# A change to a kernel

A Trainium2 kernel in Tile. Each change is traced through the code before it is run; then its result is given, and at the end why.

## The inputs

From the reference program:

~~~python
kernel_name = 'mk_xattn_seq_d1_seqx_r2_d3dc25'
_drawn_inputs = setup_inputs
def setup_inputs(seed: int=0):
    np.random.seed(seed)
    _w = jnp.asarray
    def _rec_inputs():
        import jax
        import jax.numpy as jnp
        _rk = jax.random.key(seed)
        x = -0.0003929 + 0.9999 * jax.random.normal(jax.random.fold_in(_rk, 1), (8, 512, 1024), jnp.float32)
        _lenS = 512 - jax.random.randint(jax.random.fold_in(_rk, 7), (8,), 0, max(1, 512 // 4) + 1, jnp.int32)
        _lenS2 = 512 - jax.random.randint(jax.random.fold_in(_rk, 8), (8,), 0, max(1, 512 // 4) + 1, jnp.int32)
        _ctx_2048P = jax.random.normal(jax.random.fold_in(_rk, 11), (8, 16, 1024), jnp.float32)
        _ctx_2048c = jax.random.dirichlet(jax.random.fold_in(_rk, 511), 0.3 * jnp.ones((16,), jnp.float32), (8, 512))
        _ctx_2048t = jnp.einsum('bsk,bkd->bsd', _ctx_2048c, _ctx_2048P)
        _ctx_2048t = _ctx_2048t * jax.lax.rsqrt(jnp.mean(jnp.square(_ctx_2048t)) + 1e-12) * 0.953939
        ctx_2048 = 2.81802e-05 + 1.00001 * (_ctx_2048t + 0.3 * jax.random.normal(jax.random.fold_in(_rk, 611), (8, 512, 1024), jnp.float32))
        return (x, ctx_2048)
    x, ctx_2048 = _rec_inputs()
    def _L0_xattn_setup():
        import jax, jax.numpy as jnp
        import numpy as np
        B, C1, C2, N = (8, 512, 512, 1024)
        D = C2 // 8
        key = jax.random.key(seed)
        ks = jax.random.split(key, 8)
        s1 = 1.0 / np.sqrt(C1)
        s2 = 1.0 / np.sqrt(C2)
        return {'x1': jax.random.normal(ks[0], (B, C1, N), jnp.float32), 'x2': jax.random.normal(ks[1], (B, C2, N), jnp.float32), 'Wq': jax.random.uniform(ks[2], (D, C1), jnp.float32, -s1, s1), 'bq': jax.random.uniform(ks[3], (D,), jnp.float32, -s1, s1), 'Wk': jax.random.uniform(ks[4], (D, C2), jnp.float32, -s2, s2), 'bk': jax.random.uniform(ks[5], (D,), jnp.float32, -s2, s2), 'Wv': jax.random.uniform(ks[6], (C1, C2), jnp.float32, -s2, s2), 'bv': jax.random.uniform(ks[7], (C1,), jnp.float32, -s2, s2)}
    _L0_xattn_all = _L0_xattn_setup()
    _L0_xattn_in = {k: v for k, v in _L0_xattn_all.items() if k in ('Wq', 'bq', 'Wk', 'bk', 'Wv', 'bv')}
    del _L0_xattn_all
    return {'x': x, 'ctx_2048': ctx_2048, 'L0_xattn_Wq': _L0_xattn_in['Wq'], 'L0_xattn_bq': _L0_xattn_in['bq'], 'L0_xattn_Wk': _L0_xattn_in['Wk'], 'L0_xattn_bk': _L0_xattn_in['bk'], 'L0_xattn_Wv': _L0_xattn_in['Wv'], 'L0_xattn_bv': _L0_xattn_in['bv']}
def setup_inputs(seed=0):
    import zlib
    import numpy as np
    out = dict(_drawn_inputs(seed))
    spreads = {}
    factors = {'L0_xattn_bq': 2.746, 'L0_xattn_bk': 8.0}
    for name, (base, spread) in spreads.items():
        noise = np.random.default_rng([zlib.crc32(name.encode()), seed]).standard_normal(out[name].shape)
        drawn = base * np.exp(spread * noise) if base else spread * noise
        out[name] = jnp.asarray(drawn.astype(out[name].dtype))
    for name, factor in factors.items():
        out[name] = (out[name] * factor).astype(out[name].dtype)
    return out
~~~

## The kernel

This version passes the check below. Parts that the changes do not touch are left out, as marked.

~~~python
from contextlib import ExitStack
import concourse.bass as bass
import concourse.tile as tile
from concourse import mybir
from concourse.bass import ts
from concourse.bass_isa import ReduceOp
from concourse._compat import with_exitstack
F32 = mybir.dt.float32
AF = mybir.ActivationFunctionType
ALU = mybir.AluOpType
@with_exitstack
def kernel_body(
    ctx: ExitStack,
    tc: tile.TileContext,
    x1: bass.AP,
    x2: bass.AP,
    x2T: bass.AP,
    wqk: bass.AP,
    bqk: bass.AP,
    wvT: bass.AP,
    bv: bass.AP,
    out: bass.AP,
):
    nc = tc.nc
    P = 128
    B, C, N = x1.shape
    D = wqk.shape[3]
    CT = C // P
    H = 512
    MH = N // P // 2
    WARM = 12
    lo, hi = slice(0, D), slice(D, 2 * D)
    const = ctx.enter_context(tc.tile_pool(name="const", bufs=1))
    sb = ctx.enter_context(tc.tile_pool(name="sb", bufs=1))
    dram = ctx.enter_context(
        tc.tile_pool(name="dram", bufs=2, space=bass.MemoryType.DRAM)
    )
    ps_s = ctx.enter_context(
        tc.tile_pool(name="ps_s", bufs=4, space=bass.MemoryType.PSUM)
    )
    ps_a = ctx.enter_context(
        tc.tile_pool(name="ps_a", bufs=1, space=bass.MemoryType.PSUM)
    )
    wqk_sb = const.tile([P, 2, CT, D], F32, name="wqk_sb")
    bqk_sb = const.tile([P, 2], F32, name="bqk_sb")
    wq_sb, wk_sb = wqk_sb[:, 0], wqk_sb[:, 1]
    bq_sb, bk_sb = bqk_sb[:, 0:1], bqk_sb[:, 1:2]
    bv_sb = const.tile([P, CT], F32, name="bv_sb")
    w = {
        k: const.tile([P, 2, C // 2], F32, name=f"w_{k}")
        for k in ("11", "12", "21", "22", "S1", "S2", "S4")
    }
    def load_values():
        for r in range(2):
            for k in range(2):
                nc.sync.dma_start(w[f"{r + 1}{k + 1}"], wvT[r, k])
    def left_sums(a, *ks):
        for k in ks:
            if k == "S3":
                nc.vector.tensor_tensor(a["21"], a["11"], a["21"], ALU.subtract)
                a["S3"] = a["21"]
            elif k == "S4":
                nc.vector.tensor_tensor(a[k], a["12"], a["S2"], ALU.subtract)
            else:
                x, y = {"S1": ("21", "22"), "S2": ("11", "S1")}[k]
                nc.vector.tensor_tensor(a[k], a[x], a[y], ALU.subtract)
    def value_sums(*ks):
        for k in ks:
            out, x, y, op = {
                "S1": ("S1", "21", "22", ALU.add),
                "S2": ("S2", "S1", "11", ALU.subtract),
                "S3": ("21", "11", "21", ALU.subtract),
                "S4": ("S4", "12", "S2", ALU.subtract),
            }[k]
            nc.vector.tensor_tensor(w[out], w[x], w[y], op)
        w["S3"] = w["21"]
    class Batch:
        def __init__(self, b):
            self.b = b
            self.a, self.e, self.t, self.y, self.o = {}, {}, {}, {}, {}
            self.mx, self.top, self.den, self.few, self.rden, self.row = {}, {}, {}, {}, {}, {}
            self.tmp, self.bank = {}, {}
            self.inner = {}
            self.six = 2 <= b < B - 2
            self.one = b >= 1
            self.three = 1 <= b < B - 1
    def load_x(s, x):
        s.x = sb.tile([P, CT, N], F32, tag="x", name=f"x_{s.b}_{x.tensor.name}")
        for c in range(CT):
            nc.sync.dma_start(s.x[:, c, :], x[s.b, ts(c, P), :])
    def load_a(s, *ks):
        for k in ks:
            s.a[k] = sb.tile(
                [P, MH, C // 2], F32, tag=f"a{k}", name=f"a{k}_{s.b}", bufs=1 + (k[0] == "2")
            )
            nc.sync.dma_start(s.a[k], x2T[s.b, int(k[0]) - 1, int(k[1]) - 1])
    def sum_a(s, *ks):
        for k in ks:
            if k != "S3":
                s.a[k] = sb.tile([P, MH, C // 2], F32, tag=f"a{k}", name=f"a{k}_{s.b}")
        left_sums(s.a, *ks)
    def copied_s4(s):
        s.a["S4"] = sb.tile([P, MH, C // 2], F32, tag="aS4", name=f"aS4_{s.b}")
        nc.scalar.mul(s.a["S4"], s.a["S2"], -1.0)
    def add_s4(s):
        nc.gpsimd.dma_start(s.a["S4"], x2T[s.b, 0, 1], accum_op=ALU.add)
    def begin_s1(s):
        s.a["S1"] = sb.tile([P, MH, C // 2], F32, tag="aS1", name=f"aS1_{s.b}")
        nc.scalar.mul(s.a["S1"], s.a["22"], -1.0)
    def end_s1(s):
        nc.gpsimd.dma_start(s.a["S1"], x2T[s.b, 1, 0], accum_op=ALU.add)
    def negate(s, k):
        if k == "S2":
            s.a[k] = sb.tile([P, MH, C // 2], F32, tag="aS2", name=f"aS2_{s.b}")
        else:
            s.a[k] = s.a["21"]
        nc.scalar.mul(s.a[k], s.a["S1" if k == "S2" else "21"], -1.0)
    def add_11(s, k):
        nc.gpsimd.dma_start(s.a[k], x2T[s.b, 0, 0], accum_op=ALU.add)
    def project(s, nm, w_sb, bank=None):
        if bank:
            ps = ps_a.tile([P, H], F32, tag=bank, name=f"ps_{nm}_{s.b}")
        else:
            ps = ps_s.tile([P, H], F32, tag="s", name=f"ps_{nm}_{s.b}")
# ... lines 125 to 134 left out
    def queries(s, bank=None):
        ps = project(s, "q", wq_sb, bank)
        s.q = sb.tile([P, N], F32, tag="q", name=f"q_{s.b}", bufs=2)
        def evict():
            halves = ((0, lo, hi), (1, hi, lo))
            for h, r, o in halves:
                nc.scalar.activation(
                    s.q[r, ts(h, H)], ps[r, :], AF.Identity, bias=bq_sb[r, :]
                )
            for h, r, o in halves:
                nc.sync.dma_start(s.q[o, ts(h, H)], s.q[r, ts(h, H)])
        return evict
    def keys(s, bank=None):
        ps = project(s, "k", wk_sb, bank)
        s.k = sb.tile([P, H], F32, tag="k", name=f"k_{s.b}")
        nc.scalar.activation(s.k, ps, AF.Identity, bias=bk_sb)
    def scores(s, h, i, bank=None, parts=(slice(0, 512),)):
        if i == 0:
            s.e[h] = sb.tile([P, 2, MH, H], F32, tag=f"e{h}", name=f"e_{s.b}_{h}")
        e = s.e[h]
        name = f"{s.b}_{h}_{i}"
        ps = [
            ps_a.tile([P, H], F32, tag=f"{bank}{g}", name=f"ps_s{bank}{g}_{name}")
            if bank else ps_s.tile([P, H], F32, tag="s", name=f"ps_s{g}_{name}")
            for g in range(2)
        ]
        def score(n):
            for g, r in ((0, lo), (1, hi)):
                nc.tensor.matmul(
                    ps[g][:, n], s.k[r, ts(i, P)], s.q[r, ts(h, H)][:, n], start=True, stop=True
                )
        for n in parts:
            score(n)
        def copy(*halves):
            for g in halves or range(2):
                nc.scalar.copy(e[:, g, i, :], ps[g])
        copy.ps, copy.score = ps, score
        return copy
    def fold(s, h, i, kind, op):
        e = s.e[h]
        if i == 1:
            s.mx[h] = sb.tile([P, 2, H], F32, tag="fold", name=f"{kind}_{s.b}_{h}", bufs=2)
        f = s.mx[h]
        nc.vector.tensor_tensor(f, e[:, :, 0, :] if i == 1 else f, e[:, :, i, :], op)
    def folds(s, h, kind, op, to=MH):
        for i in range(1, to):
            fold(s, h, i, kind, op)
            yield
    def fold_halves(s, h, op):
        f = s.mx[h]
        nc.vector.tensor_tensor(f[:, 0, :], f[:, 0, :], f[:, 1, :], op)
    def highest(s, h, halves=True):
        if halves:
            fold_halves(s, h, ALU.max)
        s.top[h] = sb.tile([P, H], F32, tag="top", name=f"top_{s.b}_{h}", bufs=2)
        nc.gpsimd.partition_all_reduce(s.top[h], s.mx[h][:, 0, :], P, ReduceOp.max)
    def total(s, h):
        fold_halves(s, h, ALU.add)
        reduce_total(s, h)
    def sum_1(s):
        t = s.t["T3"]
        s.mx[1] = sb.tile([P, 2, H], F32, tag="fold", name=f"sum_{s.b}_1", bufs=2)
        nc.vector.tensor_tensor(s.mx[1], t[:, 0:2, :], t[:, 2:4, :], ALU.add)
        fold_halves(s, 1, ALU.add)
    def total_1(s):
        sum_1(s)
        reduce_total(s, 1)
    def reduce_total(s, h):
        s.den[h] = sb.tile([P, H], F32, tag="den", name=f"den_{s.b}_{h}", bufs=2)
        nc.gpsimd.partition_all_reduce(s.den[h], s.mx[h][:, 0, :], P, ReduceOp.add)
        s.few[h] = sb.tile([P, H // P], F32, tag="few", name=f"few_{s.b}_{h}", bufs=2)
        nc.gpsimd.dma_start(
            s.few[h], s.den[h][0:1, :].rearrange("o (p f) -> o p f", p=P)
        )
    def invert(s, h):
        nc.vector.reciprocal(s.few[h], s.few[h])
        s.row[h] = row = dram.tile([1, H], F32, tag="row", name=f"row_{s.b}_{h}")
        nc.gpsimd.dma_start(row.rearrange("o (p f) -> (o p) f", p=P), s.few[h])
    def spread(s, h):
        s.rden[h] = s.den[h]
        nc.gpsimd.dma_start(s.rden[h], s.row[h].broadcast_to([P, H]))
    def shares(s, h):
        invert(s, h)
        spread(s, h)
    def first_exponentials(s, g, i):
        e = s.e[0][:, g, i, :]
        nc.vector.tensor_tensor(e, e, s.top[0], ALU.subtract)
        nc.scalar.activation(e, e, AF.Exp)
    def lower(s, h, i):
        e = s.e[h][:, :, i, :]
        top = s.top[h].unsqueeze(1).to_broadcast([P, 2, H])
        nc.vector.tensor_tensor(e, e, top, ALU.subtract)
    def lowers(s, h, of, to):
        for i in range(of, to):
            lower(s, h, i)
            yield
    def exponential(s, h, i):
        e = s.e[h][:, :, i, :]
        nc.scalar.activation(e, e, AF.Exp)
    def exponentials(s, h, i):
        lower(s, h, i)
        exponential(s, h, i)
    def right_sums(t, k):
        x, y = {"T1": ("12", "11"), "T2": ("T1", "22"), "T3": ("22", "12")}[k]
        nc.vector.tensor_tensor(t[k], t[x], t[y], ALU.subtract if k == "T1" else ALU.add)
    def open_t(s):
        for n in ("T1", "T2"):
            s.t[n] = sb.tile([P, MH, H], F32, tag=f"e{n}", name=f"e{n}_{s.b}")
        e0, e1 = s.e[0], s.e[1]
        s.t |= {"11": e0[:, 0], "12": e1[:, 0], "21": e0[:, 1], "22": e1[:, 1]}
        s.t["T3"] = s.t["12"]
    def copy_t4(s, parts=(0, 2)):
        if parts[0] == 0:
            s.t["T4"] = sb.tile([P, MH, H], F32, tag="eT4", name=f"eT4_{s.b}")
        t4 = s.t["T4"]
        for i in parts:
            nc.scalar.mul(t4[:, i : i + 2, :], s.t["21"][:, i : i + 2, :], -1.0)
    def add_t4(s):
        t4 = s.t["T4"]
        for i in (0, 2):
            nc.gpsimd.dma_start(t4[:, i : i + 2, :], s.t["T2"][:, i : i + 2, :], accum_op=ALU.add)
    def sum_t3(s, i):
        t3 = s.t["T3"][:, i : i + 2, :]
        nc.gpsimd.dma_start(t3, s.t["22"][:, i : i + 2, :], accum_op=ALU.add)
    def copy_u6(s, j):
        if j == 0:
            s.tmp[6] = sb.tile([P, 2, H], F32, tag="u6", name=f"uy6_{s.b}")
        nc.scalar.copy(s.tmp[6][:, j, :], s.bank["a", j])
    def copy_u1(s, j):
        if j == 0:
            s.tmp[1] = sb.tile([P, 2, H], F32, tag="y22" if s.six else "yT1", name=f"uy1_{s.b}")
        nc.scalar.copy(s.tmp[1][:, j, :], s.bank["a", j])
    def sum_e(s, *ks):
        order = [(k, i) for i in (0, 2) for k in ks]
        for k, i in order if s.b == 0 else sorted(order):
            right_sums({n: v[:, i : i + 2, :] for n, v in s.t.items()}, k)
    def half_sums(s, part, *ks):
        for k in ks:
            right_sums({n: v[:, part, :] for n, v in s.t.items()}, k)
    def parts_6(s, k0):
        def part(j, k):
            nc.tensor.matmul(
                s.bank["a", j], s.a["S2"][:, k, ts(j, P)], s.t["T2"][:, k, :], start=False, stop=False, skip_group_check=True
            )
# ... lines 279 to 283 left out
        s.tmp[6] = sb.tile([P, 2, H], F32, tag="u6", name=f"uy6_{s.b}")
# ... lines 285 to 288 left out
    def keys_parts(s):
        ps = ps_s.tile([P, H], F32, tag="s", name=f"ps_k_{s.b}")
        s.k = sb.tile([P, H], F32, tag="k", name=f"k_{s.b}")
        def add(*tiles):
            for c in tiles:
                for h, r in ((0, lo), (1, hi)):
                    nc.tensor.matmul(
                        ps[r, :], wk_sb[:, c, :], s.x[:, c, ts(h, H)], start=(c == 0), stop=(c == CT - 1)
                    )
            if c == CT - 1:
                nc.scalar.activation(s.k, ps, AF.Identity, bias=bk_sb)
        return add
    def sum_y(s, k):
        y = s.y
        if k == "T2":
            for n in ("T1", "T2", "T4"):
                y[n] = sb.tile([P, 2, H], F32, tag=f"y{n}", name=f"y{n}_{s.b}")
            nc.vector.tensor_tensor(y["T2"], y["11"], y["T3"], ALU.add)
        else:
            nc.vector.tensor_tensor(y[k], y["22" if k == "T1" else "21"], y["T2"], ALU.subtract)
    HALVES = left, right = slice(0, H // 2), slice(H // 2, H)
    MULT = {
# ... lines 311 to 318 left out
    def o_bank(s, bank):
        return {"a": "c", "c": "a"}[bank] if s.b == B - 1 else bank
    def multiply(s, stage, i, left, right, n_k, hook=None, rows=range(2)):
# ... lines 322 to 327 left out
        for j in rows:
            if opens:
                s.bank[bank, j] = ps_a.tile(
# ... lines 331 to 342 left out
            if i in (1, 6, 5):
                if j == 0:
                    s.tmp[i] = sb.tile([P, 2, H], F32, tag=f"u{i}", name=f"u{stage}{i}_{s.b}")
# ... lines 346 to 348 left out
    def multiply_o1(s):
        for j in range(2):
            s.bank["p", j] = ps = ps_s.tile([P, H], F32, tag="s", name=f"ps_o1{j}_{s.b}")
            for k in range(2):
                nc.tensor.matmul(
                    ps, w["11"][:, k, ts(j, P)], s.y["11"][:, k, :], start=k == 0, stop=False, skip_group_check=True
                )
            s.bank["a", j] = a = ps_a.tile([P, H], F32, tag=f"a{j}", name=f"ps_oa{j}_{s.b}_1")
            nc.scalar.copy(a, ps)
    LEFT = (
# ... lines 359 to 362 left out
    )
    def weave(*streams):
        streams = list(streams)
        while streams:
            for stream in list(streams):
                if next(stream, "end") == "end":
                    streams.remove(stream)
    def singly(*operations):
        for operation in operations:
            operation()
            yield
    def in_turn(*streams):
        for stream in streams:
            yield from stream
    def left_stream(s, i, x, tag):
        v = {f"{p + 1}{q + 1}": x[:, ts(q, MH // 2), ts(p, P)] for p in range(2) for q in range(2)}
        sums = sb.tile([P, 4, MH // 2, P], F32, tag=tag, name=f"aI{i}_{s.b}")
        s.inner[i] = v
        for z, (k, x, y, op) in enumerate(LEFT):
            v[k] = sums[:, z]
            nc.vector.tensor_tensor(v[k], v[x], v[y], op)
            yield
    def inner_left(s, i, x, tag):
        weave(left_stream(s, i, x, tag))
    def right_stream(s, i, x, *tags):
        half = x.shape[1] // 2
        v = {f"{q + 1}{r + 1}": x[:, ts(q, half), ts(r, H // 2)] for q in range(2) for r in range(2)}
        last = 4 // len(tags)
        shape = [P, last, half, H // 2]
        sums = [sb.tile(shape, F32, tag=t, name=f"eI{i}{t}_{s.b}") for t in tags]
        both, t2, t4 = sums[0][:, 0:2], sums[-1][:, last - 2], sums[-1][:, last - 1]
        part = x.rearrange("p (q k) (r n) -> p q k r n", q=2, r=2)
        nc.vector.tensor_tensor(
            both, part[:, :, :, 1, :], part[:, 0].rearrange("p k r n -> p r k n"), ALU.subtract
        )
        s.inner[i, "t"] = v | {"T1": both[:, 0], "T3": both[:, 1], "T2": t2, "T4": t4}
        yield
        nc.vector.tensor_tensor(t2, both[:, 0], v["22"], ALU.subtract)
        yield
        nc.vector.tensor_tensor(t4, v["21"], t2, ALU.add)
        yield
    def inner_right(s, i, x, *tags):
        weave(right_stream(s, i, x, *tags))
    def inner_product(s, i, z, ps, opens, *copies):
        ka, kb, _, _ = MULT[z]
        n_k = s.inner[i][ka].shape[1]
        for k in range(n_k):
            nc.tensor.matmul(
                ps,
                s.inner[i][ka][:, k, :],
                s.inner[i, "t"][kb][:, k, :],
                start=opens and k == 0,
                stop=z in (2, 3, 4) and k == n_k - 1,
                skip_group_check=True,
            )
        for copy in copies:
            nc.scalar.copy(copy, ps)
    def inner_parts(s, i):
        ks = ("third", "chain") if i in ((1, 6, 7) if s.six else (2, 7)) else ("chain", "third")
        of = {k: ps_s.tile([P, H], F32, tag="s", name=f"ps_i{i}{k}_{s.b}")[:, left] for k in ks}
        return of["chain"], of["third"]
    def left_values(i, k):
        x = w[k]
        inner_w[i] = v = {f"{p + 1}{q + 1}": x[:, q : q + 1, ts(p, P)] for p in range(2) for q in range(2)}
        over = k == "11"
        sums = const.tile([P, 4 - over, 1, P], F32, name=f"w_I{k}")
        for z, (k, x, y, op) in enumerate(LEFT[1:] + LEFT[:1]):
            v[k] = v["21"] if over and z == 3 else sums[:, z]
            nc.vector.tensor_tensor(v[k], v[x], v[y], op)
            yield
    ORDER573 = (
        (5, 0), (5, 1), (7, 1), (7, 7), (3, 7), (3, 1), "hook0", (7, 6), (7, 2), (5, 2), (7, 5), (7, 4),
        (3, 6), (3, 2), (7, 3), "seven", (5, 3), (3, 4), (3, 5), (4, 0), (3, 3), "three", (4, 1), (4, 2), (4, 3),
    )
    def multiply_573(s, hook):
        s.inner["o7"], s.inner["o3"] = inner_w["o7"], inner_w["o3"]
        c = [ps_a.tile([P, H], F32, tag=f"c{j}", name=f"ps_oc{j}_{s.b}_7") for j in range(2)]
        chain, third = inner_parts(s, "o7")
        d = [ps_s.tile([P, H], F32, tag="s", name=f"ps_od{j}_{s.b}_3") for j in range(2)]
        for j in range(2):
            s.bank["c", j], s.bank["d", j] = c[j], d[j]
        v = sb.tile([P, 2, H], F32, tag="aI3", name=f"vo73_{s.b}")[:, 0]
        v7, v3, copy = v[:, left], v[:, right], nc.scalar.copy
        u5 = s.tmp[5] = sb.tile([P, 2, H], F32, tag="u5", name=f"uo5_{s.b}")
        u7 = s.tmp[7] = sb.tile([P, 2, H], F32, tag="r", name=f"uo7_{s.b}")
# ... lines 448 to 464 left out
        def complete(b1, v):
            b = b1.rearrange("p (a n) -> p a n", a=2)
            nc.vector.tensor_tensor(b, b, v.unsqueeze(1).to_broadcast([P, 2, H // 2]), ALU.add)
        for x in ORDER573:
            if x == "seven":
                complete(c[1], v7)
                copy(u7[:, 0, :], c[0])
                yield
            elif x == "three":
                copy(u7[:, 1, :], c[1])
                complete(d[1], v3)
                yield
            elif isinstance(x, str):
                hook(int(x[-1]))
            elif x[0] in (5, 4):
                i, jk = x
                j, k = divmod(jk, 2)
# ... lines 482 to 489 left out
                )
                if i == 5 and k == 1:
                    copy(u5[:, j, :], s.bank[bank, j])
            else:
# ... lines 494 to 498 left out
    def multiply_57(s, hook):
        s.inner["o7"] = inner_w["o7"]
        on, fresh = o_bank(s, "a"), o_bank(s, "c")
        bank = [ps_a.tile([P, H], F32, tag=f"{fresh}{j}", name=f"ps_o{fresh}{j}_{s.b}_7") for j in range(2)]
        s.bank[fresh, 0], s.bank[fresh, 1] = b0, b1 = bank
        chain, third = inner_parts(s, "o7")
        if s.one:
            v = sb.tile([P, H], F32, tag="top", name=f"vo7_{s.b}", bufs=2)[:, left]
        else:
            v = sb.tile([P, 2, H], F32, tag="aI3", name=f"vo7_{s.b}")[:, 0, left]
        s.tmp[5] = sb.tile([P, 2, H], F32, tag="u5", name=f"uo5_{s.b}")
        def plain(i, j, *ks):
            ps, (ka, kb) = s.bank[on, j], (("S1", "T1"), ("S4", "22"))[i == 3]
            for k in ks:
                nc.tensor.matmul(
                    ps,
                    w[ka][:, k, ts(j, P)],
                    s.y[kb][:, k, :],
                    start=False,
                    stop=i == 3 and k == 1,
                    skip_group_check=True,
                )
            if i == 5 and 1 in ks:
                nc.scalar.copy(s.tmp[5][:, j, :], ps)
        plain(5, 0, 0, 1)
        inner_product(s, "o7", 1, chain, True, b0[:, left])
        inner_product(s, "o7", 7, third, True, v)
        hook(0)
        plain(5, 1, 0)
        inner_product(s, "o7", 6, chain, False, b1[:, left])
        hook(1)
        inner_product(s, "o7", 2, b0[:, left], False)
        plain(5, 1, 1)
        inner_product(s, "o7", 5, chain, False, b0[:, right])
        inner_product(s, "o7", 4, b1[:, left], False)
        nc.scalar.copy(b1[:, right], chain)
        plain(3, 0, 0)
        inner_product(s, "o7", 3, b0[:, right], False)
        plain(3, 0, 1)
        plain(3, 1, 0, 1)
        def complete():
            b = b1.rearrange("p (a n) -> p a n", a=2)
            nc.vector.tensor_tensor(b, b, v.unsqueeze(1).to_broadcast([P, 2, H // 2]), ALU.add)
        return complete
    def multiply_seeded(s, i, v_tag, hooks={}, bank=None):
        bank = bank or MULT[i][2]
        def fresh(j):
            s.bank[bank, j] = ps = ps_a.tile(
                [P, H], F32, tag=f"{bank}{j}", name=f"ps_y{bank}{j}_{s.b}_{i}"
            )
            return ps
        b0 = fresh(0)
        chain, third = inner_parts(s, i)
        if v_tag == "top" or s.b == B - 1 and v_tag == "r":
            v = sb.tile([P, H], F32, tag="top", name=f"v{i}_{s.b}", bufs=2)[:, left]
        else:
            v = sb.tile([P, 2, H], F32, tag=v_tag, name=f"v{i}_{s.b}")[:, 0, left]
        seeded = s.six and i == 5
        if seeded:
            nc.scalar.copy(third, s.v6)
        def step(z, ps, opens, out=None, of=None):
            inner_product(s, i, z, ps, opens)
            if out is not None:
                nc.scalar.copy(out, of)
            if z in hooks:
                hooks[z]()
        step(1, chain, True, b0[:, left], chain)
        step(7, third, not seeded, v, third)
        if s.six and i == 6:
            s.v6 = v
        b1 = fresh(1)
        step(6, chain, False, b1[:, left], chain)
        step(2, b0[:, left], False)
        step(5, chain, False, b0[:, right], chain)
        step(4, b1[:, left], False, b1[:, right], chain)
        step(3, b0[:, right], False)
        def complete(b1=b1):
            b = b1.rearrange("p (a n) -> p a n", a=2)
            nc.vector.tensor_tensor(b, b, v.unsqueeze(1).to_broadcast([P, 2, H // 2]), ALU.add)
        return complete
# ... lines 579 to 590 left out
    def multiply_41(s):
        s.inner["o1"] = inner_w["o1"]
        last = s.b == B - 1
        *inner, four0, four1 = (
            ps_s.tile([P, H], F32, tag="s", name=f"ps_i4{k}_{s.b}")
# ... lines 596 to 598 left out
        c, a = (
            [ps_a.tile([P, H], F32, tag=f"{k}{j}", name=f"ps_o{k}{j}_{s.b}_1") for j in range(2)] for k in (to, grow)
# ... lines 601 to 603 left out
        if last:
            v = sb.tile([P, H], F32, tag="top", name=f"v41_{s.b}", bufs=2)
        else:
            v = sb.tile([P, 2, H], F32, tag="r", name=f"v41_{s.b}")[:, 0]
# ... lines 608 to 639 left out
        def complete(b1, v):
            b = b1.rearrange("p (a n) -> p a n", a=2)
            nc.vector.tensor_tensor(b, b, v.unsqueeze(1).to_broadcast([P, 2, H // 2]), ALU.add)
# ... lines 643 to 662 left out
        complete(four1, v4)
    def join_67(s):
        nc.vector.tensor_tensor(s.tmp[6], s.tmp[6], s.tmp[7], ALU.add)
    def copy_7(s, j):
        if j == 0:
            s.tmp[7] = sb.tile([P, 2, H], F32, tag="u1", name=f"uy7_{s.b}")
        nc.scalar.mul(s.tmp[7][:, j, :], s.bank["c", j], -1.0)
    def evict_t3(s):
        s.y["T3"] = y = sb.tile([P, 2, H], F32, tag="y12", name=f"yT3_{s.b}")
        for j in range(2):
            nc.vector.tensor_tensor(
                y[:, j, :], s.tmp[7][:, j, :], s.bank["c", j], ALU.subtract
            )
    def scale_y(s, *ks):
        for k in ks:
            rden = s.rden[k in ("T3", "22")].unsqueeze(1).to_broadcast([P, 2, H])
            nc.vector.tensor_tensor(s.y[k], s.y[k], rden, ALU.mult)
    RESULT = {"11": ("c", 1), "22": ("c", 5), "12": ("a", None), "21": ("c", 6)}
    def evict_y(s, k):
        bank, add = RESULT[k]
        if k == "21" and s.one:
            bank = "four"
        if k == "22":
            bank, add = "a", 6
        s.y[k] = y = sb.tile([P, 2, H], F32, tag=f"y{k}", name=f"y{k}_{s.b}")
        for j in (1, 0) if bank == "four" else range(2):
            if k == "21":
                nc.vector.tensor_tensor(y[:, j, :], s.tmp[add][:, j, :], s.bank[bank, j], ALU.subtract)
            else:
                nc.vector.tensor_tensor(y[:, j, :], s.bank[bank, j], s.tmp[add][:, j, :], ALU.add)
    def block(s, k, x):
        r, h = int(k[0]) - 1, int(k[1]) - 1
        return x[s.b, 2 * r * P : 2 * (r + 1) * P, ts(h, H)].rearrange("(t p) n -> p t n", p=P)
    def add_x1(s, k):
        nc.gpsimd.dma_start(s.tmp[RESULT[k][1]], block(s, k, x1), accum_op=ALU.add)
    def with_x1(s, k, j):
        r, h = int(k[0]) - 1, int(k[1]) - 1
        x = s.x[:, 2 * r + j, ts(h, H)]
        nc.vector.tensor_tensor(x, x, s.tmp[RESULT[k][1]][:, j, :], ALU.add)
    def evict_o(s, k, hook=None):
        bank, add = RESULT[k] if k != "11" else ("c" if s.one else "p", None)
        if bank != "p":
            bank = o_bank(s, bank)
        if s.three and k in ("12", "22"):
            bank, add = ("d", 5) if k == "12" else ("a", 7)
        r, h = int(k[0]) - 1, int(k[1]) - 1
        def bias(j):
            return bv_sb[:, 2 * r + j : 2 * r + j + 1]
        if s.b == B - 1:
            for j in range(2):
                o = s.x[:, 2 * r + j, ts(h, H)]
                nc.vector.scalar_tensor_tensor(o, s.bank[bank, j], bias(j), o, ALU.add, ALU.add)
                nc.sync.dma_start(out[s.b, ts(2 * r + j, P), ts(h, H)], o)
            return
        if add is None:
            o = sb.tile([P, 2, H], F32, tag="u1" if k == "11" else "r", name=f"r{k}_{s.b}")
            for j in range(2):
                nc.scalar.activation(o[:, j, :], s.bank[bank, j], AF.Identity, bias=bias(j))
                if hook:
                    hook(j)
        else:
            u = s.tmp[add]
            o = sb.tile([P, 2, H], F32, tag="y12", name=f"o{k}_{s.b}") if k == "21" else u
            for j in range(2):
                nc.vector.scalar_tensor_tensor(
                    o[:, j, :], s.bank[bank, j], bias(j), u[:, j, :], ALU.add, ALU.add
                )
        def leave():
            if k != "21":
                nc.gpsimd.dma_start(o, block(s, k, x1), accum_op=ALU.add)
            nc.sync.dma_start(block(s, k, out), o)
        if hook is None and k in ("12", "22"):
            return leave
        leave()
    def finish(s):
        bank = o_bank(s, "c")
        tiles = (
            (0, slice(0, H), s.bank[bank, 0], False),
            (1, left, ps_a.tile([P, H], F32, tag=f"{o_bank(s, 'a')}0", name="ps_last1"), True),
            (1, right, ps_s.tile([P, H], F32, tag="s", name="ps_last2"), True),
# ... lines 743 to 760 left out
    def add_tile(s, h, i):
        nc.gpsimd.dma_start(s.mx[h], s.e[h][:, :, i, :], accum_op=ALU.add)
    def copy_first(s, h):
        s.mx[h] = sb.tile([P, 2, H], F32, tag="fold", name=f"sum_{s.b}_{h}", bufs=2)
        nc.scalar.copy(s.mx[h], s.e[h][:, :, 0, :])
    def sums(s, h):
        for i in range(1, MH):
            fold(s, h, i, "sum", ALU.add)
        total(s, h)
    def head_queries(s, x_sb, h, n, bank=None):
        if bank:
            ps = ps_a.tile([P, H], F32, tag=bank, name=f"ps_q_{s.b}_{h}")
        else:
            ps = ps_s.tile([P, H], F32, tag="s", name=f"ps_q_{s.b}_{h}")
        def add(*tiles):
            for c in tiles:
                for r in (lo, hi):
                    nc.tensor.matmul(
                        ps[r, n], wq_sb[:, c, :], x_sb[:, c, ts(h, H)][:, n], start=(c == 0), stop=(c == CT - 1)
                    )
            if c == CT - 1:
                nc.scalar.activation(s.q[:, ts(h, H)][:, n], ps[:, n], AF.Identity, bias=bq_sb)
        return add
    def head_keys(s, n, bank):
        ps = ps_a.tile([P, H], F32, tag=bank, name=f"ps_k{bank}_{s.b}")
        def add(*tiles):
            for c in tiles:
                for h, r in ((0, lo), (1, hi)):
                    nc.tensor.matmul(
                        ps[r, n], wk_sb[:, c, :], s.x[:, c, ts(h, H)][:, n], start=(c == 0), stop=(c == CT - 1)
                    )
            if c == CT - 1:
                nc.scalar.activation(s.k[:, n], ps[:, n], AF.Identity, bias=bk_sb)
        return add
    def head(s):
        s.q = sb.tile([P, N], F32, tag="q", name=f"q_{s.b}", bufs=2)
        s.k = sb.tile([P, H], F32, tag="k", name=f"k_{s.b}")
        x1_sb = sb.tile([P, CT, N], F32, tag="x", name="x1_head")
        x2_sb = sb.tile([P, 2, MH, H], F32, tag="e1", name="x2_head")
# ... lines 800 to 804 left out
        warm = sb.tile([P, P], F32, tag="y22", name="warm")
        nc.vector.memset(warm, 0.0)
        ps = ps_a.tile([P, H], F32, tag="a0", name="ps_warm")
# ... lines 808 to 825 left out
        tiles = range(CT)
# ... lines 827 to 830 left out
        s.mx[0] = f = sb.tile([P, 2, H], F32, tag="fold", name=f"max_{s.b}_0", bufs=2)
# ... lines 832 to 867 left out
    def head_second(s, n):
        scores(s, 1, 3)()
        fold(s, 1, 2, "max", ALU.max)
        value_sums("S1", "S2")
        fold(s, 1, 3, "max", ALU.max)
        queries(n)()
        load_x(n, x2)
        highest(s, 1)
        sum_a(s, "S2")
        for i in range(MH - 1):
            exponentials(s, 1, i)
    def scores_and(n, h, i_bank, bank, project):
        for i in range(MH):
            scores(n, h, i, bank if i == i_bank else None)()
        return project()
    def nothing():
        pass
    def period(s, n, nn, nnn):
        late = s.b >= 1
        five = late and n is not None
        def first(i, rows=range(2)):
            multiply(s, "y", i, s.a, s.t, MH, rows=rows)
        def second(i):
            if i == 1:
                multiply_o1(s)
            else:
                multiply(s, "o", i, w, s.y, 2)
        def next_queries():
            evict = queries(nn, "c0")
            load_x(nn, x2)
            if late:
                return evict
            evict()
        def next_keys():
            keys(nn)
            if nnn:
                load_x(nnn, x1)
        def scores_0():
            then = scores_and(n, 0, 1, "c", next_queries if nn else nothing)
            if s.six:
                copy_u6(s, 0)
                copy_u6(s, 1)
                nc.gpsimd.dma_start(s.tmp[6], s.tmp[1], accum_op=ALU.add)
                add_t4(s)
                weave(folds(n, 0, "max", ALU.max), right_stream(s, 7, s.t["T3"], "yT1", "yT2"))
                highest(n, 0)
            elif s.b:
                weave(folds(n, 0, "max", ALU.max), right_stream(s, 7, s.t["T3"], "yT1", "yT2"))
                highest(n, 0)
            return then
        def add_exponential(i):
            exponential(n, 0, i)
            add_tile(n, 0, i)
        def while_11(j):
            if not five:
                if j:
                    early_s2()
            elif j == 0 and nn:
                add_exponential(3)
        def while_57(j):
            if nn:
                exponential(n, 1, j)
            elif j == 0:
                add_exponential(3)
            else:
                exponential(n, 1, 0)
        def early_s2():
            negate(n, "S2")
            add_11(n, "S2")
        def first_sum():
            copy_first(n, 0)
            add_tile(n, 0, 1)
        if not s.t:
            open_t(s)
        if s.b == 0:
            multiply(s, "y", 1, s.a, s.t, MH, hook=lambda: negate(s, "S3"))
            add_11(s, "S3")
            head_second(s, n)
            half_sums(s, slice(0, 1), "T1", "T2")
            half_sums(s, slice(1, 2), "T1", "T2")
            exponentials(s, 1, MH - 1)
            half_sums(s, slice(2, 3), "T1", "T2")
            copied_s4(s)
            add_s4(s)
            copy_t4(s)
            half_sums(s, slice(3, 4), "T1", "T2")
            fold(s, 0, 3, "sum", ALU.add)
            load_a(n, "11")
            weave(left_stream(s, 5, s.a["S1"], "i2"))
            first(2)
            total(s, 0)
            evict_y(s, "11")
            more_keys = keys_parts(n)
            more_keys(0, 1)
            parts_6(s, 0)
            more_keys(2, 3)
            load_x(nn, x1)
            parts_6(s, 2)
            sum_e(s, "T3")
            weave(right_stream(s, 5, s.t["T1"], "y21", "u5"))
            total_1(s)
            add_t4(s)
# ... lines 970 to 993 left out
        else:
# ... lines 995 to 1019 left out
            complete_2 = multiply_seeded(
                s, 2, "yT1" if s.six else "y22", {5: lambda: copy_u1(s, 0), 4: lambda: copy_u1(s, 1)}
            )
            if n is None:
                copy_t4(s)
                add_t4(s)
                sum_a(s, "S4")
                inner_left(s, 4, s.a["22"], "a12")
            if s.b > 1:
                total_1(s)
            complete_2()
            evict_y(s, "11")
            if early or n is None:
                invert(s, 0)
            if n is None:
                spread(s, 0)
            if s.six:
                multiply_seeded(s, 6, "top", {6: lambda: copy_t4(s, (0,)), 4: lambda: copy_t4(s, (2,))})
            else:
# ... lines 1039 to 1042 left out
            if n:
                weave(left_stream(s, 7, s.a["S3"], "yT4"))
            if s.six:
                weave(*sums_5)
            else:
                if n:
                    sum_a(s, "S4")
                if s.b == 1:
                    total_1(s)
            if n:
                evict_q = scores_0()
                spread(s, 0)
            if n is None:
                weave(right_stream(s, 7, s.t["T3"], "yT1", "yT2"), left_stream(s, 3, s.a["S4"], "aI3"))
            complete_5 = multiply_seeded(
                s, 5, "r" if s.six else "top", {6: evict_q} if five and nn else {}, "a"
            )
            complete_5()
            if s.b > 1:
                shares(s, 1)
            if n is None:
                for leave in s.leave:
                    leave()
            if n:
                sums_3 = right_stream(s, 3, s.t["22"], "eT1")
                next(sums_3)
                if s.b == 1:
                    shares(s, 1)
                weave(left_stream(s, 3, s.a["S4"], "aI3"), sums_3)
                lower(n, 0, 0)
            else:
                inner_right(s, 3, s.t["22"], "eT1")
            complete_7 = multiply_seeded(s, 7, "y12")
            complete_7()
            hooks = {7: lambda: copy_7(s, 1)}
            if n:
                hooks |= {6: lambda: exponential(n, 0, 0), 4: lambda: exponential(n, 0, 1)}
            copy_7(s, 0)
            if n:
                lower(n, 0, 1)
            if n and nn is None:
                scale_y(s, "11")
                inner_right(s, "o1", s.y["11"], "i2")
            complete_3 = multiply_seeded(s, 3, "r", hooks, "c")
            if n is None:
                scale_y(s, "11")
                inner_right(s, "o1", s.y["11"], "i2")
            join_67(s)
            evict_y(s, "22")
            if n is None:
                inner_right(s, 4, s.t["T4"], "eT2")
            sums_4 = (left_stream(s, 4, s.a["22"], "a12"), right_stream(s, 4, s.t["T4"], "eT2"))
            if n:
                weave(*sums_4)
            complete_3()
            evict_t3(s)
        if n:
            if s.b:
                load_a(n, "11")
            if nn is None:
                load_x(n, x1)
            if nn:
                scores_and(n, 1, 2, "a", nothing)
            else:
# ... lines 1107 to 1112 left out
            if s.b == 0:
                exponential(n, 0, 0)
            elif nn:
                first_sum()
            if nn:
                begin_s1(n)
                end_s1(n)
                next_keys()
        if five and nn is None:
            scale_y(s, "T3")
            fold(n, 1, 1, "max", ALU.max)
            sum_y(s, "T2")
            fold(n, 1, 2, "max", ALU.max)
        elif five:
            scale_y(s, "11")
            weave(
                right_stream(s, "o1", s.y["11"], "i2"),
                in_turn(singly(lambda: scale_y(s, "T3")), folds(n, 1, "max", ALU.max, 2)),
            )
            sum_y(s, "T2")
            fold(n, 1, 2, "max", ALU.max)
            scale_y(s, "22")
        else:
            if late:
                scale_y(s, "T3", "22")
            sum_y(s, "T2")
            if s.b == 0:
                sum_y(s, "T1")
        hooks = {}
        if s.b == 0:
            hooks = {6: lambda: exponential(n, 0, 1), 4: lambda: copy_first(n, 0)}
        if five:
            fold(n, 1, 3, "max", ALU.max)
            products = multiply_41(s)
            next(products)
            highest(n, 1)
            next(products, None)
            if nn is None:
                first_sum()
                begin_s1(n)
                end_s1(n)
        elif late:
            weave(multiply_41(s))
        else:
            multiply_seeded(s, 4, "r", hooks)()
        if n:
            load_a(n, "12")
        if nn:
            load_a(nn, "21", "22")
        evict_y(s, "21")
        scale_y(s, "21")
        if n is None:
            sum_y(s, "T1")
        if five:
            if nn is None:
                scale_y(s, "22")
            sum_y(s, "T1")
            weave(
                in_turn(lowers(n, 0, 2, MH), lowers(n, 1, 0, 2)),
                in_turn(right_stream(s, "o7", s.y["T3"], "eT1"), right_stream(s, "o3", s.y["22"], "eT2")),
            )
        if s.b == 0:
            add_tile(n, 0, 1)
            sum_y(s, "T4")
        if n is None:
            sum_y(s, "T4")
            inner_right(s, "o7", s.y["T3"], "eT1")
        if s.b == 0:
            second(1)
        if s.b == 0:
            exponentials(n, 0, 2)
            exponentials(n, 0, 3)
            add_tile(n, 0, 2)
            weave(folds(n, 1, "max", ALU.max))
            highest(n, 1)
            value_sums("S3", "S4")
            weave(left_values("o7", "21"))
        second(6)
        if five:
            add_exponential(2)
        if s.b == 0:
            add_tile(n, 0, 3)
# ... lines 1195 to 1199 left out
        if s.b == 0:
            lower(n, 1, 0)
            lower(n, 1, 1)
        second(2)
        evict_o(s, "11", while_11 if n else None)
        if n:
            if five:
                sums_1 = left_stream(n, 1, n.a["11"], "i2")
                next(sums_1)
                weave(sums_1, singly(lambda: lower(n, 1, 2), lambda: sum_y(s, "T4")))
        if late:
            if s.three:
                parts = multiply_573(s, while_57)
                next(parts)
            else:
                complete_7 = multiply_57(s, lambda j: None)
            if five:
                while_57(1)
                if nn is None:
                    exponential(n, 1, 1)
                exponential(n, 1, 2)
                early_s2()
        else:
            second(5)
        if s.b == 0:
            exponential(n, 1, 0)
            exponential(n, 1, 1)
        if s.b == 0:
            exponentials(n, 1, 2)
        if n is None:
            for k in ("21", "22"):
                for j in range(2):
                    with_x1(s, k, j)
        if s.three:
            next(parts)
        elif late:
            complete_7()
        else:
            second(7)
        leave = evict_o(s, "22")
        if five:
            exponentials(n, 1, 3)
        if five:
            open_t(n)
            if nn:
                sum_e(n, "T1")
                sum_t3(n, 0)
                sum_t3(n, 2)
        if five:
            leave()
        if s.b == 0:
            exponentials(n, 1, 3)
            inner_left(n, 1, n.a["11"], "i2")
        if n:
            weave(
                in_turn(
                    right_stream(n, 1, n.e[0][:, 0], "yT1", "yT2"), right_stream(n, 2, n.e[0][:, 1], "eT4")
                ),
                left_stream(n, 2, n.a["12"], "aI3" if n.six else "aS4"),
            )
            if s.b == 0:
                second(3)
            last = evict_o(s, "12")
            if five:
                negate(n, "S3")
                add_11(n, "S3")
            n.leave = [last] if five else [leave, last]
            if s.three:
                next(parts, None)
            else:
                second(4)
            total(n, 0)
            evict_o(s, "21")
        else:
            evict_o(s, "12")
            finish(s)
    inner_w = {}
# ... lines 1277 to 1281 left out
_OUT = (8, 512, 1024)
def kernel(x, ctx_2048, L0_xattn_Wq, L0_xattn_bq, L0_xattn_Wk, L0_xattn_bk, L0_xattn_Wv, L0_xattn_bv):
# ... lines 1284 to 1298 left out
    for name, a in laid.items():
        a = _np.ascontiguousarray(a)
        arrays[f"in_{name}_dram"] = a
        args.append(nc.dram_tensor(f"in_{name}_dram", a.shape, mybir.dt.from_np(a.dtype), kind="ExternalInput").ap())
    args.append(nc.dram_tensor("out_0_dram", _OUT, F32, kind="ExternalOutput").ap())
# ... lines 1304 to 1308 left out
~~~

## The check

Each version is built for the chip and then run in the instruction-level simulator with its race detector on. The run must end, and the outputs must be finite and agree with the reference within bounds. A version can fail by a data race, a semaphore race, a deadlock, NaN or inf, wrong values, a read of memory that it has not written, or a refusal by the build. The simulator fills memory that was never written with NaN and refuses most reads of bytes that still belong to an earlier tile. Tile gives a tile its slot at its first write; tiles of one tag take their slots in the order in which the code first writes them, while other ready work may be reordered; a deadlock over slots is found when the kernel is built.

## Change 1, to the kernel above

~~~diff
--- before.py
+++ after.py
@@ -431,8 +431,8 @@
             nc.vector.tensor_tensor(v[k], v[x], v[y], op)
             yield
     ORDER573 = (
-        (5, 0), (5, 1), (7, 1), (7, 7), (3, 7), (3, 1), "hook0", (7, 6), (7, 2), (5, 2), (7, 5), (7, 4),
-        (3, 6), (3, 2), (7, 3), "seven", (5, 3), (3, 4), (3, 5), (4, 0), (3, 3), "three", (4, 1), (4, 2), (4, 3),
+        (5, 0), "hook0", (5, 1), (7, 1), (7, 7), (3, 7), (3, 1), "hook1", (7, 6), (7, 2), (5, 2), (7, 5), (3, 6),
+        (3, 2), (7, 4), (5, 3), "hook2", (7, 3), "seven", (3, 4), (3, 5), (4, 0), (3, 3), "three", (4, 1), (4, 2), (4, 3),
     )
     def multiply_573(s, hook):
         s.inner["o7"], s.inner["o3"] = inner_w["o7"], inner_w["o3"]
@@ -441,7 +441,7 @@
         d = [ps_s.tile([P, H], F32, tag="s", name=f"ps_od{j}_{s.b}_3") for j in range(2)]
         for j in range(2):
             s.bank["c", j], s.bank["d", j] = c[j], d[j]
-        v = sb.tile([P, 2, H], F32, tag="aI3", name=f"vo73_{s.b}")[:, 0]
+        v = sb.tile([P, 2, H], F32, tag="y21", name=f"vo73_{s.b}")[:, 0]
         v7, v3, copy = v[:, left], v[:, right], nc.scalar.copy
         u5 = s.tmp[5] = sb.tile([P, 2, H], F32, tag="u5", name=f"uo5_{s.b}")
         u7 = s.tmp[7] = sb.tile([P, 2, H], F32, tag="r", name=f"uo7_{s.b}")
@@ -472,6 +472,7 @@
                 yield
             elif x == "three":
                 copy(u7[:, 1, :], c[1])
+                yield
                 complete(d[1], v3)
                 yield
             elif isinstance(x, str):
@@ -922,15 +923,10 @@
             if not five:
                 if j:
                     early_s2()
-            elif j == 0 and nn:
-                add_exponential(3)
-        def while_57(j):
-            if nn:
-                exponential(n, 1, j)
             elif j == 0:
                 add_exponential(3)
-            else:
-                exponential(n, 1, 0)
+        def while_573(j):
+            exponential(n, 1, j)
         def early_s2():
             negate(n, "S2")
             add_11(n, "S2")
@@ -1087,15 +1083,23 @@
             if n is None:
                 scale_y(s, "11")
                 inner_right(s, "o1", s.y["11"], "i2")
-            join_67(s)
-            evict_y(s, "22")
+            joined = s.six
+            if joined:
+                nc.gpsimd.dma_start(s.tmp[6], s.tmp[7], accum_op=ALU.add)
+            else:
+                join_67(s)
+                evict_y(s, "22")
             if n is None:
                 inner_right(s, 4, s.t["T4"], "eT2")
             sums_4 = (left_stream(s, 4, s.a["22"], "a12"), right_stream(s, 4, s.t["T4"], "eT2"))
             if n:
                 weave(*sums_4)
+                lower(n, 0, 2)
+                lower(n, 0, 3)
             complete_3()
             evict_t3(s)
+            if joined:
+                evict_y(s, "22")
         if n:
             if s.b:
                 load_a(n, "11")
@@ -1168,7 +1172,7 @@
                 scale_y(s, "22")
             sum_y(s, "T1")
             weave(
-                in_turn(lowers(n, 0, 2, MH), lowers(n, 1, 0, 2)),
+                lowers(n, 1, 0, 2),
                 in_turn(right_stream(s, "o7", s.y["T3"], "eT1"), right_stream(s, "o3", s.y["22"], "eT2")),
             )
         if s.b == 0:
@@ -1209,16 +1213,10 @@
                 weave(sums_1, singly(lambda: lower(n, 1, 2), lambda: sum_y(s, "T4")))
         if late:
             if s.three:
-                parts = multiply_573(s, while_57)
+                parts = multiply_573(s, while_573)
                 next(parts)
             else:
                 complete_7 = multiply_57(s, lambda j: None)
-            if five:
-                while_57(1)
-                if nn is None:
-                    exponential(n, 1, 1)
-                exponential(n, 1, 2)
-                early_s2()
         else:
             second(5)
         if s.b == 0:
@@ -1231,20 +1229,19 @@
                 for j in range(2):
                     with_x1(s, k, j)
         if s.three:
+            lower(n, 1, 3)
             next(parts)
-        elif late:
-            complete_7()
-        else:
-            second(7)
-        leave = evict_o(s, "22")
-        if five:
-            exponentials(n, 1, 3)
+            leave = evict_o(s, "22")
+            exponential(n, 1, 3)
+            early_s2()
+        else:
+            if late:
+                complete_7()
+            else:
+                second(7)
+            leave = evict_o(s, "22")
         if five:
             open_t(n)
-            if nn:
-                sum_e(n, "T1")
-                sum_t3(n, 0)
-                sum_t3(n, 2)
         if five:
             leave()
         if s.b == 0:
@@ -1259,6 +1256,8 @@
             )
             if s.b == 0:
                 second(3)
+            if s.three:
+                next(parts)
             last = evict_o(s, "12")
             if five:
                 negate(n, "S3")
@@ -1268,6 +1267,10 @@
                 next(parts, None)
             else:
                 second(4)
+            if five and nn:
+                sum_e(n, "T1")
+                sum_t3(n, 0)
+                sum_t3(n, 2)
             total(n, 0)
             evict_o(s, "21")
         else:
~~~

### Trace

1. Hunks in order.
- H1: `ORDER573` is reordered, with three hooks ("hook0", "hook1", "hook2") where there was one. It touches PSUM c0, c1, d0, d1, chain, third, the a banks, and u5.
- H2: `v` (vo73) moves from tag "aI3" to tag "y21", bufs=1, shape [P,2,H].
- H3: a new `yield` between `copy(u7[:, 1, :], c[1])` and `complete(d[1], v3)`.
- H4: `while_11` runs `add_exponential(3)` for every `five` batch; `while_57` becomes `while_573`, `exponential(n, 1, j)`.
- H5: for `s.six`, `join_67` becomes an accumulating DMA u7→u6 and `evict_y(s, "22")` moves after `evict_t3`; `lower(n, 0, 2)` and `lower(n, 0, 3)` move up.
- H6: lowers of e0 leave the weave.
- H7: the explicit exponentials and `early_s2` after the first `next(parts)` are removed.
- H8: `lower(n,1,3)`, `next(parts)`, `evict_o("22")`, `exponential(n,1,3)`, `early_s2`; the T1/T3 sums are removed.
- H9: one more `next(parts)` before `evict_o("12")`.
- H10: `sum_e(n,"T1")` and `sum_t3` are reinserted before `total(n, 0)`.

2. Batches. B=8. `three` and `five` both hold for b=1..6, `six` for b=2..5, and nn is None at b=6. Batches 0 and 7 take the else branch of H8, which has the old calls in the old order.

3. H2, the tag "y21". Who holds the single slot when vo73 is first written? `evict_y(s, "21")` allocates `s.y["21"]` with `tag=f"y{k}"`, so "y21". Its printed readers are `scale_y(s, "21")` and `sum_y(s, "T4")`, the latter reading `y["21"]`. Both are written before `multiply_573`: `sum_y T4` sits in the weave with `sums_1`.

4. Is y21 also a matmul operand later? The products follow Winograd's form. The printed ones are w11·y11 (1), S1·T1 (5), S4·22 (3) and inner_w["o7"] with y["T3"] (7). `sum_y` makes T2 and T4. That leaves w12, w22 and S2 as left factors and y21, T4 and T2 as right factors. `MULT` (lines 311 to 318) is left out, so the pairing is not printed for stage o. The stage-y calls show the numbering: `left_stream(n, 2, n.a["12"])` goes with `right_stream(n, 2, n.e[0][:, 1])`, which is t["21"]. Product 4 pairs a["22"] with t["T4"], and `parts_6` pairs S2 with T2. So y21 belongs to product 2, `second(2)`, written before `multiply_573`. The product 4 inside `ORDER573` reads T4. All readers of y21 precede the first write of vo73 in the code, and none depends on it, so the slot can free.

5. The next printed user of "y21" is `evict_y(n, "21")` in the following period. The `right_stream(s, 5, ..., "y21", "u5")` call is printed for b=0 only. Lines 995 to 1019 are left out and may use the tag at the start of a period, which comes after the last read of v, `complete(d[1], v3)`, in code order. Sizes: 2·512·4 = 4096 bytes, equal to y21's, so no growth.

6. Why the tag moved. `left_stream(n, 2, ..., "aI3" if n.six else "aS4")` is written before the new `next(parts)` of H9. Under the old tag the VectorE write would have waited on `complete(d[1], v3)`, now written later. With "y21" that cycle is absent.

7. Generator steps for b=1..6. The yields fall after "seven", inside "three" (new), and at the end of "three". Call 1 runs through "seven". Call 2 runs (3,4), (3,5), (4,0), (3,3) and `copy(u7[:, 1, :], c[1])`. `evict_o("22")` follows, reading bank a and u7: row 0 was copied at "seven" and row 1 in call 2. Call 3 runs `complete(d[1], v3)`, and then `evict_o("12")` reads bank d and u5. Call 4, `next(parts, None)`, runs (4,1)..(4,3) before `evict_o("21")`. Four calls meet three yields plus the end.

8. Order inside H1. Product 7: 1, 7, 6, 2, 5, 4, 3, unchanged. Product 3: 7, 1, 6, 2, 4, 5, 3, unchanged. (5,0)..(5,3) all now precede "seven", so both u5 rows (`i == 5 and k == 1`, at jk=1 and 3) are written well before call 3. (7,4) and (5,3) cross only entries of other products. The bank table (lines 448 to 464, 494 to 498) is left out. (4,0) still follows `copy(u7[:, 0, :], c[0])`, and (4,1).. still follow the copy of c[1].

9. e1 of batch n. `lower` 0 and 1 run in the H6 weave, 2 in the `sums_1` weave, and 3 in H8. Exponentials: hooks give j=0,1,2 through `int(x[-1])`, and H8 gives 3. Each slice is lowered once and then exponentiated once. The old b=6 path had hook0 = `add_exponential(3)`; `while_11(0)` now covers it, after `first_sum()` and `add_exponential(2)`.

10. e0 of batch n. Are `lower(n,0,2)` and `lower(n,0,3)` after `highest(n, 0)`? Yes, it runs in `scores_0` earlier in the same else branch. For b=0 the separate `exponentials(n,0,2/3)` remain, and H5 lies in the else branch, so nothing is lowered twice. On the "top" ring (bufs=2), top[0]'s last read comes earlier than before, which only frees the slot sooner. For b=6 `first_sum` adds tile 1, and tiles 2 and 3 are added after their exponentials.

11. H5, the DMA. It accumulates SBUF to SBUF from GpSimd, which the Trainium skill's page DMA: Bandwidth & Descriptors names as the only issuer for accumulation. It warns that another access between the read and the write is lost. u6's earlier writers are `copy_u6` and the DMA from tmp[1]. u7 rows come from `copy_7(s,0)` and hook 7, both traced before. Tile tracks these accesses, so the DMA waits on them and `evict_y("22")` waits on the DMA. `evict_t3` only reads u7.

12. Does anything reclaim a bank before the delayed `evict_y("22")`? In between stand `left_stream` ("a12"), `right_stream` ("eT2"), the lowers, `complete_3` and `evict_t3` (bank c, tag "y12"); none opens a0 or a1. `scores_and(n, 1, 2, "a")` comes after. `scale_y("22")` also comes later.

13. H10. `sum_e(n,"T1")` reads t12 before `sum_t3` overwrites it in place (`T3` is `t["12"]`), and that order is kept. Tile eT1 is first written after `right_stream("o7", ..., "eT1")`, whose readers ended in call 1. The right streams for n read only e0. Readers of T1 and T3 lie in the next period. `early_s2` still precedes every use of n.a["S2"], and `begin_s1`/`end_s1` precede it.

14. Weighing. Every e slice gets one lower and one exponential, the yields match the evictions, and no pool grows. The riskiest new access is the ScalarE write of vo73 into the "y21" slot. It closes because `second(2)` and `sum_y(s, "T4")` stand before `multiply_573`. Residual risk lies in a slot cycle through the lines left out. The forecast is a pass.

Verdict before the run: it passes the check (chance of passing: 77 in 100).

### Result

The version passed the check.

## Why change 1 passed

A near version deadlocked:

~~~text
DeadlockException: Deadlock detected!
Tile aI2_2_1305 (needed by I-1306, InstTensorTensor from kernel.py::383) is waiting for a slot of tag 'aI3' of pool 'sb' (bufs=1); all of that tag's slots are held by vo73_1_1250.
If the tiles on a line above must be live at the same time, raise bufs= for their tag or give some of them another tag.
  line 1302, in kernel: with _tile.TileContext(nc) as tc:
~~~

From that version to this one (the hunks that bear on the fault; 12 others are left out):

~~~diff
--- before.py
+++ after.py
@@ -442,5 +442,5 @@
         for j in range(2):
             s.bank["c", j], s.bank["d", j] = c[j], d[j]
-        v = sb.tile([P, 2, H], F32, tag="aI3", name=f"vo73_{s.b}")[:, 0]
+        v = sb.tile([P, 2, H], F32, tag="y21", name=f"vo73_{s.b}")[:, 0]
         v7, v3, copy = v[:, left], v[:, right], nc.scalar.copy
         u5 = s.tmp[5] = sb.tile([P, 2, H], F32, tag="u5", name=f"uo5_{s.b}")
~~~

The weak place is the single slot behind `v`, tile vo73. By the pattern of `multiply_57` (the writing lines are left out), ScalarE writes it during the first `next(parts)`, and its last reader is `complete(d[1], v3)`. The added `yield` after `copy(u7[:, 1, :], c[1])` pushes that reader into a later `next(parts)`, written after the weave that holds `left_stream(n, 2, n.a["12"], "aI3" if n.six else "aS4")`.

In the near version vo73 still had tag "aI3". The message shows the outcome: `aI2_2_1305` waits for a slot of tag 'aI3' (bufs=1) held by `vo73_1_1250`. Batch 2 is the first with `six`, so batch 1's vo73 is the first to collide. The message does not name the rest of the cycle. The sums of `left_stream` and `complete` both run on VectorE, but the place of `complete` in the near version is not printed. What closes the cycle is therefore not shown.

The rule comes from the message and the code: a bufs=1 tag takes a new tile only after the holder's last read. In the original kernel `complete(d[1], v3)` ran in the second `next(parts)`, before that weave, which protected "aI3".

The line `tag="y21"` takes vo73 off that slot. The earlier holder `s.y["21"]` is read by `sum_y(s, "T4")` and, by the numbering, `second(2)`, both before `multiply_573`. The new tag alone, on the near version, is not run. The build found the deadlock, so no program reached a chip.

The trace in hindsight. Step 6 decided it: it named the wait on the "aI3" slot that the near version's message shows. Steps 3 and 4 cleared the new tag. 

Step 4 rested on left-out lines: `MULT` is not printed, so pairing y21 with `second(2)` was inferred from the stage-y numbering. Step 5 leaned on unprinted lines at the start of a period, and step 8 on the unprinted bank table of `multiply_573`.

The pass settles, for the build and the simulator, the slot-cycle doubt of step 14 and the values under the new order. The accumulating DMA of step 11 on a chip is not run.

To carry over. When a change delays the last read of a tile in a bufs=1 tag, for example by adding a `yield` to a generator, list every other tile of that tag first written between the old and the new position of that read. Check the earlier holder's last readers the same way when the tile moves to another tag.
